# A change to a kernel

A Trainium2 kernel in raw Bass for eight cores. Each change is traced through the code before it is run; then its result is given, and at the end why.

## The inputs

From the reference program:

~~~python
kernel_name = 'mk_prb_d1_jaxref_2048_4ddb0f'
~~~

The reference program's inputs, by name, type and shape, before any split over the cores:

~~~text
L0_attn_x: float32 [4, 4096, 2048]
L0_attn_Wq: float32 [2048, 2048]
L0_attn_Wk: float32 [2048, 2048]
L0_attn_Wv: float32 [2048, 2048]
L0_attn_Wgk1: float32 [2048, 16]
L0_attn_Wgk2: float32 [16, 2048]
L0_attn_bgk2: float32 [2048]
L0_attn_Wg: float32 [2048, 2048]
L0_attn_gnorm_w: float32 [128]
L0_attn_Wo: float32 [2048, 2048]
L0_ffn_Wr: float32 [2048, 8]
L0_ffn_Wg: float32 [8, 2048, 1408]
L0_ffn_Wu: float32 [8, 2048, 1408]
L0_ffn_Wd: float32 [8, 1408, 2048]
L0_ffn_Sg: float32 [2048, 5632]
L0_ffn_Su: float32 [2048, 5632]
L0_ffn_Sd: float32 [5632, 2048]
L0_ffn_Wsg: float32 [2048, 1]
~~~

## The kernel

This version passes the check below. Parts that the changes do not touch are left out, as marked.

~~~python
import numpy as np
from contextlib import ExitStack
import ml_dtypes
import concourse.bass as bass
import concourse.mybir as mybir
from concourse.bass_utils import run_bass_kernel_spmd
F32 = mybir.dt.float32
BF16 = mybir.dt.bfloat16
I32 = mybir.dt.int32
AF = mybir.ActivationFunctionType
ALU = mybir.AluOpType
T = 2048
D = 2048
H = 16
# ... lines 15 to 17 left out
NT = T // 128
F = 1408
FB = F // 128
FS = 5632
NE = 8
NSH = FS // 128
TS = 256
NX = 23
SLOTS = NX * TS
NBLK = H + NSH
SKIP = float(1 << 20)
EPS = 1e-5
LNSCALE = float(np.log(np.float32(128.0) ** np.float32(-0.5)))
SQ128 = float(np.sqrt(np.float32(128.0)))
CZ, CEPS, CE128, CONE, CLN = 0, 1, 2, 3, 4
# ... lines 33 to 39 stand in the diff
        self.eng, self.sem, self.n, self.last = eng, sem, {}, None
    def settle(self):
        if self.last:
            self.eng.wait_ge(*self.last)
    def done(self, inst, sem=None):
        sem = sem or self.sem
        self.n[sem.name] = self.n.get(sem.name, 0) + 1
        self.last = (sem, self.n[sem.name])
        return inst.then_inc(sem, 1)
class Groups:
    def __init__(self, kinds, by_v, by_s):
        self.at = {g: i for i, g in enumerate(kinds)}
# ... lines 52 to 59 left out
def pre_groups():
    out = [("v", -1, tb) for tb in range(NT)] + [("z", 0, q) for q in range(4)]
# ... lines 62 to 79 left out
def build_nc():
# ... lines 81 to 103 left out
    wfin_h = din("wfin", (4, 128, NBLK * 512))
# ... lines 105 to 121 left out
    xio = np.arange(NX, dtype=np.float32)[None, :].repeat(128, 0)
# ... lines 123 to 141 left out
    og_st = [sem("og_st0"), sem("og_st1")]
    rt_sub, rt_exp = sem("rt_sub"), sem("rt_exp")
    ffg_full, ffu_full, ffs_done, ffh_done = sem("ffg_full"), sem("ffu_full"), sem("ffs_done"), sem("ffh_done")
# ... lines 145 to 150 left out
    ed_ld = sem("ed_ld")
    eg_full, eu_full, es_done, eh_done = sem("eg_full"), sem("eu_full"), sem("es_done"), sem("eh_done")
    ed_full, eo_done, yo_st = sem("ed_full"), sem("eo_done"), [sem("yo_st0"), sem("yo_st1")]
    wf_ld = [[sem(f"wf_ld{i}_{c}") for c in range(6)] for i in range(2)]
    act_ld, xr_ld = [sem(f"act_ld{i}") for i in range(3)], [sem(f"xr_ld{i}") for i in range(3)]
    yg_ld = [sem(f"yg_ld{i}") for i in range(3)]
    fa_full, fb_full, fa_add, fb_add, f_y = sem("fa_full"), sem("fb_full"), sem("fa_add"), sem("fb_add"), sem("f_y")
# ... lines 158 to 165 left out
    idx_w = sbl("idx_w", (128, NX * FB), I32)
    idx_gu = [sbl(f"idx_gu{i}", (128, NX * FB), I32) for i in range(2)]
# ... lines 168 to 186 left out
    sb = on(rs0)
    xt = [sb("xt0", (128, D), F32), sb("xt1", (128, D), F32)]
    sb = on(rsI)
# ... lines 190 to 192 left out
    sb = on(rsX)
# ... lines 194 to 197 left out
    sb = on(rsP)
# ... lines 199 to 208 left out
    sb = on(rsFF)
# ... lines 210 to 212 left out
    sb = on(rsLN)
# ... lines 214 to 228 left out
    blk8 = sb("blk8", (128, 8), F32)
    end8 = sb("end8", (128, 8), F32)
    pre8 = sb("pre8", (128, (NT + 1) * 8), F32)
    slot2 = sb("slot2", (128, NT * 2), F32)
    xiota = sb("xiota", (128, NX), F32)
    ex = sb("ex", (128, NX), F32)
    rowb = sb("rowb", (128, FB), F32)
    same = sb("same", (128, NX), F32)
    rsLN.close()
    sb = on(rs1)
    wring = [sb(f"wring{i}", (128, KB * 128), BF16) for i in range(3)]
    zal, zmG = xt
# ... lines 241 to 247 stand in the diff
    qh = sb("qh", (128, T), BF16)
    khn = sb("khn", (128, T), BF16)
    Sf = sb("Sf", (128, 128), F32)
    sqtr = sb("sqtr", (128, 128), F32)
    sscol = sb("sscol", (128, 16), F32)
    rstdall = sb("rstdall", (128, 16), F32)
    sb = on(rsAT)
    xd = [sb(f"xd{i}", (128, D), BF16) for i in range(2)]
    sgT = sb("sgT", (128, T), BF16)
    atball = sb("atball", (128, T), BF16)
    SbfAll = sb("SbfAll", (128, NCH * 128), BF16)
    oscp = [sb(f"oscp{i}", (128, 1024), BF16) for i in range(2)]
# ... lines 260 to 265 left out
    sb = on(rsW)
    eguw = [sb(f"eguw{i}", (128, 2 * KB * 128), BF16) for i in range(FB)]
    edw = sb("edw", (128, FB * D), BF16)
# ... lines 269 to 274 left out
    sb = on(rsB)
    wfin = [sb("wfin0", (128, NBLK * 512), BF16)]
    actl = [sb("actl0", (128, NBLK * 128), BF16)]
    wfin.append(sb("wfin1", (128, NBLK * 512), BF16))
# ... lines 279 to 293 left out
    with ExitStack() as p:
        ps_pj = ps_ff + [p.enter_context(nc.psum_tensor(f"ps_pj{i}", [128, 512], F32)) for i in range(NPJ - 2)]
# ... lines 296 to 303 left out
        ps_xg = [p.enter_context(nc.psum_tensor(f"ps_xg{i}", [128, 512], F32)) for i in range(2)]
        ps_xu = [p.enter_context(nc.psum_tensor(f"ps_xu{i}", [128, 512], F32)) for i in range(2)]
    ps_xd = ps_ff
    with ExitStack() as p:
        ps_fa = [p.enter_context(nc.psum_tensor(f"ps_fa{i}", [128, 512], F32)) for i in range(3)]
        ps_fb = [p.enter_context(nc.psum_tensor(f"ps_fb{i}", [128, 512], F32)) for i in range(3)]
    GR = [Groups(pre_groups(), "zk", "v"), Groups(seg_groups(), "zkq", "gv")]
    def su_at(h, r):
        return 12 * h + r
    def tp_at(h, r):
        return 6 * h + r
    W_ORDER = [("k", 0), ("v", 0)] + [(kind, h + (kind in "kv")) for h in range(H) for kind in "qgkv"
# ... lines 316 to 321 stand in the diff
        2: [(wr9_rdy, 1), (LN[0]["cpv"], NT), (LN[0]["cps"], NT), (z1_rdy, 1)],
        3: [(XP["s_full"], H), (XP["s_in"], H), (XP["e"], H)],
        4: [(LN[1]["lg"], NT), (LN[1]["lcp"], 2 * NT), (LN[1]["lo"], NT), (LN[1]["cps"], 2 * NT)],
        5: [(cnt_full, 1), (rt_done, 1), (rt_exp, 1)],
        8: [(ffu_full, NQ), (ffh_done, NQ), (ffs_done, NQ), (SG["tp_free"], 6 * H), (SG["su_free"], 12 * H)],
        9: [(ed_full, 8 * NX), (eo_done, 8 * NX), (eh_done, FB * NX)],
    }
    def phase_wait(eng, n):
        for full, value in PHASE_END[n]:
            eng.wait_ge(full, value)
    def pe_hi(t, k, i):
        L, ps = LN[k], (ps_hi, ps_hs)[k]
# ... lines 334 to 345 left out
    def pe_lo(t, i):
        L = LN[1]
# ... lines 348 to 356 left out
    def pe_logits(t, i):
        L = LN[1]
# ... lines 359 to 393 left out
    def pe_xv(t, key, hg, tb):
        o = pe_xpj(t, GR[0].at[key])
        for kb in range(KB):
            off = kb * T + tb * 128
# ... lines 398 to 419 left out
    def pe_prefix(t):
        t.wait_ge(XP["v_ld"][0], 16)
        for tb in range(NT):
            pe_xv(t, ("v", -1, tb), 0, tb)
# ... lines 424 to 479 left out
    def pe_oT(t, h, i):
        t.wait_ge(SG["su_free"], su_at(h, 8 + 2 * i + 1) + 1)
        pe_tp(t, tp_at(h, 4 + i), oscp[i], 0)
    def pe_U(t, h, r):
        m = su_at(h, r)
# ... lines 485 to 487 left out
        for c in range(4 * r, 4 * r + 4):
            part = slice(c * 128, (c + 1) * 128)
            last = t.matmul(su[m % 2][:, (c % 4) * 128:(c % 4 + 1) * 128], khn[:, part], vnat[:, part],
                            start=True, stop=True)
        last.then_inc(SG["su_full"], 1)
    def pe_A(t, h, b):
        m = su_at(h, 4 + b)
        t.wait_ge(SG["pv"], GR[1].v[GR[1].at[("q", h, b)]])
        t.wait_ge(SG["su_free"], m - 1)
        for c in range(4 * b, 4 * b + 4):
            part = slice(c * 128, (c + 1) * 128)
            last = t.matmul(su[m % 2][:, (c % 4) * 128:(c % 4 + 1) * 128], kh[:, part], qh[:, part],
                            start=True, stop=True)
        last.then_inc(SG["su_full"], 1)
    def pe_O(t, h, b):
        m = su_at(h, 8 + b)
        t.wait_ge(SG["su_free"], max(m - 1, su_at(h, 4 + b) + 1))
        t.wait_ge(SG["state"], NCH * h + 4 * b + 4)
        for c in range(4 * b, 4 * b + 4):
            part = slice(c * 128, (c + 1) * 128)
            o = su[m % 2][:, (c % 4) * 128:(c % 4 + 1) * 128]
            t.matmul(o, atball[:, part], vnat[:, part], start=True, stop=False)
            last = t.matmul(o, qh[:, part], SbfAll[:, part], start=False, stop=True)
        last.then_inc(SG["su_full"], 1)
    def pe_head(t, h):
        def ff(i):
            if i < NHQ[h]:
                pe_ffn(t, HEADQ[h] + i)
# ... lines 516 to 542 left out
        ff(6)
        pe_O(t, h, 2)
        ff(7)
        pe_oT(t, h, 0)
        pe_O(t, h, 3)
        ff(8)
        pe_proj(t, "k", h + 1, 0)
        pe_oT(t, h, 1)
        for q in range(1, 4):
            pe_proj(t, "k", h + 1, q)
        for q in range(4):
            pe_proj(t, "v", h + 1, q)
# ... lines 555 to 561 stand in the diff
            last = t.matmul(ps_ff[0][:, :], wguB[u % 2][:, kb * 128:(kb + 1) * 128],
                            xnT[:, kb * T + q * 512: kb * T + (q + 1) * 512], start=(kb == 0), stop=(kb == KB - 1))
        last.then_inc(ffg_full, 1)
        t.wait_ge(ffh_done, n)
        for kb in range(KB):
            last = t.matmul(ps_ff[1][:, :], wguB[u % 2][:, (KB + kb) * 128:(KB + kb + 1) * 128],
                            xnT[:, kb * T + q * 512: kb * T + (q + 1) * 512], start=(kb == 0), stop=(kb == KB - 1))
        last.then_inc(ffu_full, 1)
        return last
    def pe_xt(t, x):
        t.wait_ge(xg_ld[x % 2], 16 * (x // 2 + 1))
        for r in range(4):
# ... lines 574 to 582 left out
    def pe_gu(t, x):
        t.wait_ge(xtr_free, 4 * (x + 1))
        for fb in range(FB):
            r = FB * x + fb
            t.wait_ge(egu_ld[fb], 32 * (x + 1))
            for which, (full, free) in enumerate(((eg_full, es_done), (eu_full, eh_done))):
# ... lines 589 to 596 left out
    def pe_dn(t, x):
        t.wait_ge(eh_done, FB * (x + 1))
        t.wait_ge(ed_ld, 16 * FB * (x + 1))
        for g in range(8 * x, 8 * x + 8):
            sub, dc = (g % 8) // 4, g % 4
            if g >= 2:
                t.wait_ge(eo_done, g - 1)
            for fb in range(FB):
                last = t.matmul(ps_xd[g % 2][:, :], hx[x % 2][:, fb * TS + sub * 128: fb * TS + (sub + 1) * 128],
                                edw[:, fb * D + dc * 512: fb * D + (dc + 1) * 512],
                                start=(fb == 0), stop=(fb == FB - 1))
            last.then_inc(ed_full, 1)
    def tensor_program(t):
# ... lines 610 to 615 left out
            if i and i % 4 == 0:
                t.wait_ge(rt_ld, 80)
                t.wait_ge(LN[0]["cpv"], i)
                t.wait_ge(LN[0]["cps"], i)
                last = pe_z1(t, 0, i // 4 - 1)
        last.then_inc(z1_full, 1)
        phase_wait(t, 2)
        pe_prefix(t)
        phase_wait(t, 3)
        for i in range(NT + 1):
            if i < NT:
                pe_hi(t, 1, i)
# ... lines 628 to 640 stand in the diff
            last = pe_z1(t, 1, n)
        last.then_inc(z1_full, 1)
        pe_ffn(t, RT_Q)
        pe_ffn(t, RT_Q + 1)
        t.wait_ge(z1_rdy, 2)
        for q in range(4):
            pe_z(t, 0, q)
        for n in range(RT_Q + 2, RT_Q + Z1_Q):
            pe_ffn(t, n)
        for kind in "kv":
            for q in range(4):
                pe_proj(t, kind, 0, q)
        for h in range(H):
            pe_head(t, h)
        phase_wait(t, 8)
        pe_xt(t, 0)
        for x in range(NX):
            pe_gu(t, x)
            if x + 1 < NX:
                pe_xt(t, x + 1)
            pe_dn(t, x)
        phase_wait(t, 9)
        for g in range(4 * NT):
            dc, tb = g // NT, g % NT
# ... lines 665 to 668 left out
            for b in range(NBLK):
                if tb == 0 and b % 10 == 0:
                    t.wait_ge(wf_ld[dc % 2][b // 10], 16 * (dc // 2 + 1))
                o, first, final = (ps_fa, 0, H - 1) if b < H else (ps_fb, H, NBLK - 1)
                last = t.matmul(o[g % 3][:, :], actl[g % 3][:, b * 128:(b + 1) * 128],
                                wfin[dc % 2][:, b * 512:(b + 1) * 512], start=(b == first), stop=(b == final))
                if b == final:
                    last.then_inc(fa_full if b < H else fb_full, 1)
# ... lines 677 to 687 left out
    def ve_ln_pre(v, dv):
        L = LN[0]
# ... lines 690 to 706 left out
                LN[1]["nm"])
    def ve_ln_seg(v, dv):
        L = LN[1]
        ve_stats(v, dv, 1, 0)
        ve_xnf(v, dv, 0)
        for i in range(NT):
            if i + 1 < NT:
                ve_stats(v, dv, 1, i + 1)
            v.wait_ge(L["hi"], i + 1)
            if i >= 2:
                v.wait_ge(L["ltr"], 2 * (i - 1))
            dv.settle()
# ... lines 719 to 724 stand in the diff
        return ps[:, :].rearrange("p (k m) -> p k m", k=8)
    def ve_z1(v, dv, k):
        dv.settle()
        dv.done(v.memset(z1b[0:32, :], 1.0))
        v.wait_ge(z1_full, k + 1)
        dv.settle()
        dv.done(v.tensor_copy(z1b[0:16, :], ps_z1[k][0:16, :]), z1_rdy)
    def ve_xz(v, dv, h, q):
        g = GR[0].at[("z", h, q)]
        ps, part = ps_pj[g % NPJ], slice(q * 512, (q + 1) * 512)
        v.wait_ge(XP["full"], g + 1)
        if h:
            v.wait_ge(XP["e"], h)
        dv.settle()
        dv.done(v.tensor_scalar_min(zmGp[:, part], ps[:, :], 0.0))
        dv.settle()
        dv.done(v.scalar_tensor_tensor(zalp[:, part], zmGp[:, part], -2.0, ps[:, :], ALU.mult, ALU.add), XP["pv"])
    def ve_xk(v, dv, h, q):
        g, part = GR[0].at[("k", h, q)], slice(q * 512, (q + 1) * 512)
# ... lines 744 to 747 left out
        dv.done(v.tensor_tensor(kwp[:, part], ps_pj[g % NPJ][:, :], Ep[:, part], ALU.mult), XP["pv"])
    def ve_xscan(v, dv, h):
        v.wait_ge(XP["ln"], h + 1)
        for s4 in range(4):
            part = slice(s4 * 512, (s4 + 1) * 512)
            init = 0.0 if s4 == 0 else zmGp[:, s4 * 512 - 1: s4 * 512]
            dv.settle()
            dv.done(v.tensor_tensor_scan(zmGp[:, part], zmGp[:, part], zalp[:, part], init, ALU.add, ALU.subtract))
# ... lines 756 to 771 left out
    def ve_z(v, dv, h, q):
        if h >= H:
            return
        g, part = GR[1].at[("z", h, q)], slice(q * 512, (q + 1) * 512)
# ... lines 776 to 780 left out
        dv.done(v.tensor_scalar_min(zmG[:, part], ps[:, :], 0.0))
        dv.settle()
        dv.done(v.scalar_tensor_tensor(zal[:, part], zmG[:, part], -2.0, ps[:, :], ALU.mult, ALU.add), SG["pv"])
    def ve_scan(v, dv, h):
        if h >= H:
            return
        v.wait_ge(SG["ln"], h + 1)
        for s4 in range(4):
            part = slice(s4 * 512, (s4 + 1) * 512)
            init = 0.0 if s4 == 0 else zmG[:, s4 * 512 - 1: s4 * 512]
            dv.settle()
            dv.done(v.tensor_tensor_scan(zmG[:, part], zmG[:, part], zal[:, part], init, ALU.add, ALU.subtract))
# ... lines 793 to 798 stand in the diff
        dv.done(v.tensor_tensor(G3, G3, Rg[:, :].rearrange("p (c o) -> p c o", o=1).to_broadcast([128, NCH, 128]),
                                ALU.subtract), SG["col"])
    def ve_mul(v, dv, kind, h, q, out, e):
        if h >= H:
            return
        g, part = GR[1].at[(kind, h, q)], slice(q * 512, (q + 1) * 512)
        v.wait_ge(SG["e"], h + 1)
        v.wait_ge(SG["full"], g + 1)
        dv.done(v.tensor_tensor(out[:, part], pj[g % 2][:, :], e[:, part], ALU.mult), SG["pv"])
    def ve_tp(v, dv, n, out, i):
# ... lines 809 to 815 stand in the diff
            prev = Sf[:, :] if c else S_in[:, h * DH:(h + 1) * DH]
            dv.settle()
            dv.done(v.tensor_scalar_mul(SbfAll[:, c * 128:(c + 1) * 128], prev, Rc[:, c:c + 1]), SG["state"])
            dv.done(v.scalar_tensor_tensor(Sf[:, :], prev, Rc[:, c:c + 1],
                                           su[m % 2][:, (c % 4) * 128:(c % 4 + 1) * 128], ALU.mult, ALU.add),
                    SG["su_free"] if c % 4 == 3 else None)
    def ve_mask(v, dv, h, b):
        m = su_at(h, 4 + b)
        v.wait_ge(SG["su_full"], m + 1)
        mask = triu_s[:, :].rearrange("p (o m) -> p o m", o=1).to_broadcast([128, 4, 128])
        dv.done(v.tensor_tensor(atball[:, b * 512:(b + 1) * 512].rearrange("p (c m) -> p c m", c=4),
                                su[m % 2][:, :].rearrange("p (c m) -> p c m", c=4), mask, ALU.mult), SG["su_free"])
    def ve_osc(v, dv, h, b):
        m = su_at(h, 8 + b)
# ... lines 830 to 833 left out
    def ve_og(v, dv, h, i):
# ... lines 835 to 837 left out
        if h:
            v.wait_ge(og_st[i], 16 * h)
        dv.done(v.scalar_tensor_tensor(ogh[i][:, :], tp[n % 2][:, :], gnorm_c[:, 0:1],
                                       sgT[:, i * 1024:(i + 1) * 1024], ALU.mult, ALU.mult), SG["tp_free"])
    def ve_head(v, dv, h):
        def ff(i):
            if i < NHQ[h]:
                ve_ffn(v, dv, HEADQ[h] + i)
# ... lines 846 to 848 left out
        ve_z(v, dv, h + 1, 0)
        ve_mul(v, dv, "q", h, 0, qh, E1)
        ve_z(v, dv, h + 1, 1)
        ve_tp(v, dv, tp_at(h, 2), khn, 0)
        ve_mul(v, dv, "q", h, 1, qh, E1)
        ve_z(v, dv, h + 1, 2)
        ff(1)
        ve_tp(v, dv, tp_at(h, 3), khn, 1)
        ve_mul(v, dv, "q", h, 2, qh, E1)
        ve_z(v, dv, h + 1, 3)
        ve_P(v, dv, h, 0)
# ... lines 860 to 869 stand in the diff
        ve_osc(v, dv, h, 0)
        ff(5)
        ve_osc(v, dv, h, 1)
        ff(6)
        ve_osc(v, dv, h, 2)
        ff(7)
        ve_og(v, dv, h, 0)
        ve_osc(v, dv, h, 3)
        ff(8)
        ve_mul(v, dv, "k", h + 1, 0, kh, E2)
        ve_og(v, dv, h, 1)
        for q in range(1, 4):
            ve_mul(v, dv, "k", h + 1, q, kh, E2)
# ... lines 883 to 889 stand in the diff
            v.wait_ge(ffh_st[u % 2], 16 * (u // 2))
        dv.settle()
        dv.done(v.tensor_tensor(hsbF[u % 2][:, q * 512:(q + 1) * 512], ps_ff[1][:, :], sgilF[:, :],
                                ALU.mult), ffh_done)
    def ve_xt(v, dv, x):
        for r in range(4):
            n = 4 * x + r
            v.wait_ge(xtr_full, n + 1)
            if r == 0 and x >= 2:
                v.wait_ge(eu_full, FB * (x - 1))
            dst = xgT[x % 2][:, :].rearrange("p (k m) -> p k m", k=KB)[
                :, (r % 2) * 8:(r % 2) * 8 + 8, (r // 2) * 128:(r // 2 + 1) * 128]
            dv.done(v.tensor_copy(dst, ps_xt[n % 2][:, :].rearrange("p (k m) -> p k m", k=8)), xtr_free)
    def ve_router(v, dv):
        op = dv.done
        dv.settle()
        op(v.tensor_copy(lg_n[:, :], ps_lg[:, 0:NT * 9]))
        dv.settle()
        op(v.tensor_copy(m1v[:, :], lg_n[:, 0::9]))
        for e in range(1, 8):
            dv.settle()
            op(v.tensor_tensor(m1v[:, :], m1v[:, :], lg_n[:, e::9], ALU.max))
        dv.settle()
# ... lines 913 to 920 stand in the diff
        op(v.reciprocal(sgate_n[:, :], sgate_n[:, :]))
        op(v.tensor_copy(s1_n[:, :], es_n[:, 0::9]))
# ... lines 923 to 935 stand in the diff
                dv.settle()
                op(v.tensor_tensor(rank_n[:, a::9], rank_n[:, a::9], m1v[:, :], ALU.add))
                op(v.tensor_tensor(rank_n[:, b::9], rank_n[:, b::9], m1v[:, :], ALU.subtract))
        dv.settle()
        rank3 = rank_n[:, :].rearrange("p (t e) -> p t e", e=9)[:, :, 0:8]
        es3 = es_n[:, :].rearrange("p (t e) -> p t e", e=9)[:, :, 0:8]
        def v3(a):
            return a.rearrange("p (t e) -> p t e", e=8)
        m0, m1, slot, w8, tmp8 = (r[:, :] for r in r8)
        op(v.memset(ones_b[:, :], 1.0))
        op(v.tensor_single_scalar(v3(m0), rank3, 0.0, ALU.is_equal))
        op(v.tensor_single_scalar(v3(m1), rank3, 1.0, ALU.is_equal))
        op(v.reciprocal(s1_n[:, :], s1_n[:, :]))
        op(v.memset(blk8[:, :], 0.0))
        dv.settle()
# ... lines 951 to 957 stand in the diff
        for j in range(T // TS):
            dv.settle()
            op(v.scalar_tensor_tensor(blk8[:, :], n8[:, :], float(TS * j), blk8[:, :], ALU.is_gt, ALU.add))
        dv.settle()
        op(v.tensor_copy(end8[:, :], blk8[:, :]))
        for e in range(1, 8):
            dv.settle()
            op(v.tensor_tensor(end8[:, e:e + 1], end8[:, e:e + 1], end8[:, e - 1:e], ALU.add))
        dv.settle()
        op(v.tensor_tensor(pre8[:, 0:8], end8[:, :], blk8[:, :], ALU.subtract))
        dv.settle()
        op(v.tensor_scalar_mul(pre8[:, 0:8], pre8[:, 0:8], float(TS)))
        for i in range(NT):
# ... lines 971 to 977 stand in the diff
            for src, dst in ((slot, slot2), (w8, gate2)):
                dv.settle()
                op(v.tensor_tensor(tmp8, m, src, ALU.mult))
                dv.settle()
# ... lines 982 to 994 stand in the diff
        op(v.tensor_scalar_mul(same[:, :], same[:, :], SKIP))
        dv.settle()
        op(v.scalar_tensor_tensor(ex[:, :], ex[:, :], float(F), same[:, :], ALU.mult, ALU.add))
        dv.settle()
        for fb in range(FB):
            op(v.tensor_scalar(idx_w[:, fb::FB], ex[:, :], rowb[:, fb:fb + 1], None, ALU.add))
        dv.settle()
        for i in range(2):
            op(v.tensor_scalar(idx_gu[i][:, :], idx_w[:, :], 2.0, float(i), ALU.mult, ALU.add),
               rt_done if i == 1 else None)
    def vector_program(v):
        dv = Own(v, v_own)
# ... lines 1007 to 1024 left out
        phase_wait(v, 2)
        ve_prefix(v, dv)
        phase_wait(v, 3)
        ve_ln_seg(v, dv)
        phase_wait(v, 4)
        ve_router(v, dv)
        phase_wait(v, 5)
        ve_z1(v, dv, 1)
        ve_ffn(v, dv, RT_Q)
        ve_ffn(v, dv, RT_Q + 1)
        for q in range(4):
            ve_z(v, dv, 0, q)
        ve_scan(v, dv, 0)
        for n in range(RT_Q + 2, RT_Q + Z1_Q):
            ve_ffn(v, dv, n)
# ... lines 1040 to 1043 left out
        phase_wait(v, 8)
        ve_xt(v, dv, 0)
        for x in range(NX):
# ... lines 1047 to 1054 left out
            if x + 1 < NX:
                ve_xt(v, dv, x + 1)
        phase_wait(v, 9)
        for g in range(4 * NT):
            tb = g % NT
# ... lines 1060 to 1066 left out
            for j in range(2):
                dv.settle()
                dv.done(v.scalar_tensor_tensor(f, yg[g % 3][:, j * 512:(j + 1) * 512],
                                               gate2[:, 2 * tb + j:2 * tb + j + 1], f, ALU.mult, ALU.add))
            v.wait_ge(fb_full, g + 1)
            dv.settle()
            dv.done(v.scalar_tensor_tensor(f, ps_fb[g % 3][:, :], sgate_n[:, tb:tb + 1], f, ALU.mult, ALU.add), fb_add)
    def sc_rs(s, sc, k, i):
# ... lines 1075 to 1079 left out
        sc.done(s.activation(m[:, 2:3], m[:, 2:3], AF.Exp, scale=-0.5), LN[k]["rs"])
    def sc_ln_pre(s, sc):
        L = LN[0]
        for i in range(NT + 1):
            if i < NT:
# ... lines 1085 to 1089 left out
                sc.done(s.activation(xhi[i % 2][:, :], xt4[i % 4][:, :], AF.Identity, bias=m[:, 3:4],
                                     scale=m[:, 2:3]), L["hi"])
# ... lines 1092 to 1094 left out
    def sc_hi_seg(s, sc, i):
        L = LN[1]
# ... lines 1097 to 1102 left out
    def sc_lo_evac(s, sc, i):
        L = LN[1]
# ... lines 1105 to 1108 left out
            sc.done(s.copy(loT[i % 2][:, half * 1024:(half + 1) * 1024], ps_lo[half][:, :]), L["lcp"])
    def sc_ln_seg(s, sc):
        L = LN[1]
        sc_rs(s, sc, 1, 0)
        sc_hi_seg(s, sc, 0)
        for i in range(NT):
            if i + 1 < NT:
                sc_rs(s, sc, 1, i + 1)
            for half in range(2):
                s.wait_ge(L["tr"], 2 * i + half + 1)
                sc.done(s.copy(xnT_half(i, half), ps_half(ps_hs[half])), L["cps"])
            if i:
# ... lines 1121 to 1127 stand in the diff
        if hg >= 2:
            s.wait_ge(XP["s_full"], 4 * (hg - 1))
        sc.done(s.copy(vnat4[hg % 2][:, tb * 512:(tb + 1) * 512], ps_pj[g % NPJ][:, :]), XP["ps"])
    def sc_xln(s, sc, h):
        s.wait_ge(XP["pv"], GR[0].v[GR[0].at[("z", h, 3)]])
        sc.settle()
        sc.done(s.activation(zalp[:, :], zalp[:, :], AF.Exp, scale=-1.0))
        sc.settle()
        sc.done(s.activation(zalp[:, :], zalp[:, :], AF.Ln, bias=cols[:, CONE:CONE + 1]), XP["ln"])
    def sc_xe(s, sc, h):
        s.wait_ge(XP["col"], h + 1)
        sc.settle()
        sc.done(s.activation(Ep[:, :], zmGp[:, :], AF.Exp, scale=-1.0 / 16.0, bias=gtot[:, :]), XP["e"])
    def sc_prefix(s, sc):
        for tb in range(NT):
            sc_xv(s, sc, ("v", -1, tb), 0, tb)
# ... lines 1144 to 1155 left out
                    sc.done(s.copy(kwn[:, j * 1024:(j + 1) * 1024], ps_kt[j][:, :]), XP["kn"])
                if j == 2 and h + 1 < H:
                    sc_xe(s, sc, h + 1)
    def sc_ln(s, sc, h):
        if h >= H:
            return
        s.wait_ge(SG["pv"], GR[1].v[GR[1].at[("z", h, 3)]])
        sc.settle()
        sc.done(s.activation(zal[:, :], zal[:, :], AF.Exp, scale=-1.0))
        sc.settle()
        sc.done(s.activation(zal[:, :], zal[:, :], AF.Ln, bias=cols[:, CONE:CONE + 1]), SG["ln"])
    def sc_e(s, sc, h):
# ... lines 1168 to 1174 stand in the diff
        g = GR[1].at[("g", h, q)]
        s.wait_ge(SG["full"], g + 1)
        if h:
            s.wait_ge(SG["tp_free"], tp_at(h - 1, 5) + 1)
        sc.done(s.activation(sgT[:, q * 512:(q + 1) * 512], pj[g % 2][:, :], AF.Silu), SG["ps"])
    def sc_v(s, sc, h, q):
        if h >= H:
            return
        g = GR[1].at[("v", h, q)]
        s.wait_ge(SG["full"], g + 1)
        sc.done(s.copy(vT[:, q * 512:(q + 1) * 512], pj[g % 2][:, :]), SG["ps"])
    def sc_sq(s, sc, h, b):
        m = su_at(h, 8 + b)
# ... lines 1188 to 1192 left out
                                 accum_out=sscol[:, j:j + 1]))
        r = rstdall[:, b * 4:b * 4 + 4]
        sc.settle()
        sc.done(s.activation(r, sscol[:, b * 4:b * 4 + 4], AF.Ln, bias=cols[:, CE128:CE128 + 1]))
        sc.settle()
        sc.done(s.activation(r, r, AF.Exp, scale=-0.5), og_rs)
    def sc_head(s, sc, h):
        def ff(i):
            if i < NHQ[h]:
                sc_ffn(s, sc, HEADQ[h] + i)
        ff(0)
        ff(1)
# ... lines 1205 to 1212 stand in the diff
            sc_sq(s, sc, h, b)
            ff(5 + b)
        sc_sq(s, sc, h, 3)
        ff(8)
        for q in range(4):
            sc_v(s, sc, h + 1, q)
        ff(9)
        ff(10)
    def sc_ffn(s, sc, n):
        s.wait_ge(ffg_full, n + 1)
        if n:
            s.wait_ge(ffh_done, n)
        sc.settle()
        sc.done(s.activation(sgilF[:, :], ps_ff[0][:, :], AF.Silu), ffs_done)
    def scalar_program(s):
        sc = Own(s, s_own)
        s.wait_ge(cols_rdy, 1)
        sc_ln_pre(s, sc)
        phase_wait(s, 2)
        sc_prefix(s, sc)
# ... lines 1233 to 1245 stand in the diff
        sc_ffn(s, sc, RT_Q + 1)
        sc_ln(s, sc, 0)
        for n in range(RT_Q + 2, RT_Q + Z1_Q):
            sc_ffn(s, sc, n)
        sc_e(s, sc, 0)
        for q in range(4):
            sc_v(s, sc, 0, q)
        for h in range(H):
            sc_head(s, sc, h)
        phase_wait(s, 8)
        for x in range(NX):
            for fb in range(FB):
# ... lines 1258 to 1262 left out
            for g in range(8 * x, 8 * x + 8):
                b, dc = (g // 4) % 2, g % 4
                s.wait_ge(ed_full, g + 1)
                if x and dc == 0:
                    s.wait_ge(yo_st[b], 64 * x)
                sc.done(s.copy(yo[b][:, dc * 512:(dc + 1) * 512], ps_xd[g % 2][:, :]), eo_done)
    def gp_w(g, kind, h):
        if h >= H:
            return
        w = W_AT[(kind, h)]
        if w >= 3:
            g.wait_ge(SG["full"], GR[1].at[W_ORDER[w - 3] + (3,)] + 1)
# ... lines 1275 to 1287 stand in the diff
        for m in range(n0, min(n1, NCONV)):
            rows = slice(m * 256, (m + 1) * 256)
            g.dma_start(ed_hbm[rows, :], ewd_h[rows, :]).then_inc(conv, 16)
    def gp_dispatch(g, tb):
        g.wait_ge(sc_ld[tb % 2], 16 * (tb // 2 + 1))
# ... lines 1293 to 1298 stand in the diff
        last_half = g.alloc_register("last_half")
        g.reg_mov(last_half, 2 * NE * F - 1)
        g.dma_start(wrf[:, :].rearrange("p (kb e) -> p kb e", kb=KB),
                    wr_h.rearrange("(kb p) e -> p kb e", p=128)).then_inc(rt_ld, 16)
        g.dma_start(wsgT[:, :], wsg_h.rearrange("(kb p) o -> kb (p o)", p=128)).then_inc(rt_ld, 16)
        g.dma_start(wgk1_b[:, :].rearrange("p (kb e) -> p kb e", kb=KB),
                    wgk1_h.rearrange("(kb p) e -> p kb e", p=128)).then_inc(rt_ld, 16)
        g.dma_start(wgk2_b[0:16, :], wgk2_h).then_inc(rt_ld, 16)
        g.dma_start(wgk2_b[16:17, :], bgk2_h.rearrange("(o d) -> o d", o=1)).then_inc(rt_ld, 16)
        g.wait_ge(LN[0]["hi"], 6)
        for hg in range(2):
            g.dma_start(wv4[hg][:, :], wv4_h[hg, :, :]).then_inc(XP["v_ld"][hg], 16)
        for h in range(3):
            g.dma_start(wkr[h][:, :], wk_h[h, :, :]).then_inc(XP["w_ld"][h], 16)
        for h in range(H):
            if h in (0, 4):
                hg = 2 + h // 4
                g.wait_ge(XP["full"], GR[0].at[("v", 4 * (hg - 2) - 1, 3) if hg > 2 else ("v", -1, NT - 1)] + 1)
                g.dma_start(wv4[hg % 2][:, :], wv4_h[hg, :, :]).then_inc(XP["v_ld"][hg % 2], 16)
            gp_conv(g, CONV_P * h, CONV_P * (h + 1))
# ... lines 1319 to 1325 stand in the diff
        gp_w(g, "k", 0)
        gp_w(g, "v", 0)
        gp_ffn(g, RT_Q, RT_Q + Z1_Q)
        g.wait_ge(xn_st, 16 * NT)
        for h in range(H):
            gp_w(g, "q", h)
            gp_w(g, "g", h)
            gp_ffn(g, HEADQ[h], HEADQ[h] + 2)
            gp_w(g, "k", h + 1)
            gp_dispatch(g, h)
            gp_conv(g, CONV_P * H + CONV_S * h, CONV_P * H + CONV_S * h + 1)
            gp_ffn(g, HEADQ[h] + 2, HEADQ[h] + 5)
            gp_w(g, "v", h + 1)
            gp_ffn(g, HEADQ[h] + 5, HEADQ[h] + 8)
            gp_conv(g, CONV_P * H + CONV_S * h + 1, CONV_P * H + CONV_S * h + 2)
            gp_ffn(g, HEADQ[h] + 8, HEADQ[h + 1])
        phase_wait(g, 8)
        g.wait_ge(ffh_st[0], 16 * (NU // 2))
        g.wait_ge(ffh_st[1], 16 * (NU // 2))
        for x in range(NX):
            for fb in range(FB):
                r = FB * x + fb
                if x:
                    g.wait_ge(eu_full, r - FB + 1)
                for i in range(2):
                    g.indirect_dma_start(eguw[fb][:, i * KB * 128:(i + 1) * KB * 128], None, egu_h[:, :],
                                         bass.IndirectOffsetOnAxis(ap=idx_gu[i][:, r:r + 1], axis=0),
                                         bounds_check=last_half, oob_is_err=False).then_inc(egu_ld[fb], 16)
            if x == 0:
                g.wait_ge(conv, 16 * NCONV)
            else:
                g.wait_ge(ed_full, 8 * x)
            for fb in range(FB):
                r = FB * x + fb
                g.indirect_dma_start(edw[:, fb * D:(fb + 1) * D], None, ed_hbm[:, :],
                                     bass.IndirectOffsetOnAxis(ap=idx_w[:, r:r + 1], axis=0),
                                     bounds_check=last_row, oob_is_err=False).then_inc(ed_ld, 16)
# ... lines 1363 to 1380 stand in the diff
                g.indirect_dma_start(yg[q % 3][:, j * 512:(j + 1) * 512], None, yo_hbm[dc][:, :],
                                     bass.IndirectOffsetOnAxis(ap=idx_s[:, 2 * tb + j:2 * tb + j + 1], axis=0)
                                     ).then_inc(yg_ld[q % 3], 16)
    def sy_ln(y, k, src):
        L = LN[k]
        for i in range(NT):
            nb = len(xts[k])
            if i >= nb:
                y.wait_ge((L["hi"], L["nm"])[k], i - nb + 1)
            y.dma_start(xts[k][i % nb][:, :], src[i * 128:(i + 1) * 128, :]).then_inc(L["x_ld"][i % nb], 16)
            if k and i:
                sy_xn(y, i - 1)
        if k:
            sy_xn(y, NT - 1)
    def sy_xn(y, i):
        y.wait_ge(LN[1]["hi"], i + 1)
# ... lines 1397 to 1404 stand in the diff
    def sy_xd(y, tb):
        if tb >= NT:
            return
        if tb >= 2:
            y.wait_ge(sc_st, 32 * (tb - 1))
        y.dma_start(xd[tb % 2][:, :], xn_hbm[tb * 128:(tb + 1) * 128, :]).then_inc(sc_ld[tb % 2], 16)
    def sy_og(y, h, i):
        y.wait_ge(SG["tp_free"], tp_at(h, 4 + i) + 1)
        y.dma_start(act_hbm[8 * i:8 * i + 8, :, h, :].rearrange("t p m -> p t m"),
                    ogh[i][:, :].rearrange("p (t m) -> p t m", t=8)).then_inc(og_st[i], 16)
    def sy_act(y, g):
        y.dma_start(actl[g % 3][:, :].rearrange("p (b m) -> p b m", b=NBLK),
                    act_hbm[g % NT, :, :, :]).then_inc(act_ld[g % 3], 16)
    def sync_program(y):
        y.dma_start(eye_fs[:, :], eye_f_c).then_inc(const_ld, 16)
        y.dma_start(eye_bs[:, :], eye_b_c).then_inc(const_ld, 16)
        y.dma_start(triu_s[:, :], triu_c).then_inc(const_ld, 16)
        y.dma_start(zeros_s[:, :], zeros_c).then_inc(const_ld, 16)
        y.dma_start(cols[:, CZ:CZ + 1], zcol_h).then_inc(const_ld, 16)
        y.dma_start(gnorm_c[:, 0:1], gnw_h.rearrange("(p o) -> p o", o=1)).then_inc(gnorm_ld, 16)
        sy_ln(y, 0, xpre)
        for i in range(SLOTS // 128):
            y.dma_start(xg_hbm[i * 128:(i + 1) * 128, :].rearrange("p (a d) -> p a d", a=2),
                        zeros_s[:, :].rearrange("p (o d) -> p o d", o=1).to_broadcast([128, 2, 512]).bitcast(BF16)
# ... lines 1429 to 1435 stand in the diff
        y.dma_start(rowb[:, :], rowb_c).then_inc(rk_ld, 16)
        sy_ffn(y, 0, RT_Q)
        phase_wait(y, 5)
        y.wait_ge(xn_st, 16 * NT)
        sy_xd(y, 0)
        sy_ffn(y, RT_Q, RT_Q + Z1_Q)
        for h in range(H):
            sy_xd(y, h + 1)
            sy_ffn(y, HEADQ[h], HEADQ[h] + 8)
            sy_og(y, h, 0)
            sy_ffn(y, HEADQ[h] + 8, HEADQ[h] + 9)
            sy_og(y, h, 1)
            sy_ffn(y, HEADQ[h] + 9, HEADQ[h + 1])
        phase_wait(y, 8)
        y.wait_ge(sc_st, 32 * NT)
        for b in range(2):
            y.wait_ge(og_st[b], 16 * H)
            y.wait_ge(ffh_st[b], 16 * (NU // 2))
        for x in range(NX + 1):
            if x < NX:
# ... lines 1456 to 1460 left out
            if x == NX:
                y.wait_ge(eu_full, FB * NX)
                sy_act(y, 0)
            if x:
                for b in range(2):
                    y.wait_ge(eo_done, 8 * (x - 1) + 4 * b + 4)
                    r0 = (x - 1) * TS + b * 128
                    for dc in range(4):
                        y.dma_start(yo_hbm[dc][r0:r0 + 128, :],
                                    yo[b][:, dc * 512:(dc + 1) * 512]).then_inc(yo_st[b], 16)
        phase_wait(y, 9)
        for b in range(2):
            y.wait_ge(yo_st[b], 64 * NX)
        for g in range(4 * NT + 2):
            dc, tb = g // NT, g % NT
            if g < 4 * NT:
                if g >= 3:
                    y.wait_ge(fb_full, g - 2)
# ... lines 1479 to 1482 left out
                y.dma_start(xr[g % 3][:, :],
                            xseg[tb * 128:(tb + 1) * 128, dc * 512:(dc + 1) * 512]).then_inc(xr_ld[g % 3], 16)
# ... lines 1485 to 1511 left out
def kernel(**inputs):
    x = np.ascontiguousarray(np.asarray(inputs["L0_attn_x"], dtype=np.float32))
    B, L, _ = x.shape
# ... lines 1515 to 1526 left out
    base = {
# ... lines 1528 to 1542 left out
        "wfin": np.ascontiguousarray(fin.reshape(NBLK, 128, 4, 512).transpose(2, 1, 0, 3)).reshape(4, 128, NBLK * 512),
# ... lines 1544 to 1558 left out
~~~

## The check

Each version is built for the chip and then run in the instruction-level simulator with its race detector on. The run must end, and the outputs must be finite and agree with the reference within bounds. A version can fail by a data race, a semaphore race, a deadlock, NaN or inf, wrong values, a read of memory that it has not written, or a refusal by the build. The simulator fills memory that was never written with NaN and refuses most reads of bytes that still belong to an earlier tile.

## Change 1, to the kernel above

~~~diff
--- before.py
+++ after.py
@@ -33,7 +33,7 @@
 NU = NSH
 NQ = 4 * NU
 CONV_P, CONV_S = 1, 2
-RT_Q, Z1_Q = 12, 4
+LN_Q, RT_Q, Z1_Q = 8, 20, 4
 NPJ = 5
 class Own:
     def __init__(self, eng, sem):
@@ -241,7 +241,7 @@
     vT = sb("vT", (128, T), BF16)
     vnat = sb("vnat", (128, T), BF16)
     Rg = sb("Rg", (128, 16), F32)
-    Rc = sb("Rc", (128, 16), F32)
+    Rc2 = [sb("Rc0", (128, 16), F32), sb("Rc1", (128, 16), F32)]
     E1 = sb("E1", (128, T), BF16)
     E2 = sb("E2", (128, T), BF16)
     kh = sb("kh", (128, T), BF16)
@@ -316,6 +316,9 @@
                                       if h + (kind in "kv") < H]
     W_AT = {w: i for i, w in enumerate(W_ORDER)}
     W_H = {"q": wq_h, "k": wk_h, "v": wv_h, "g": wgate_h}
+    FQ = [(n % 2, n // 2) if n < LN_Q else (n // 4, n % 4) for n in range(NQ)]
+    UFIRST = {u: n for n, (u, q) in enumerate(FQ) if q == 0}
+    ULAST = {u: n for n, (u, q) in enumerate(FQ) if q == 3}
     NHQ = [(NQ - RT_Q - Z1_Q) // H + (h < (NQ - RT_Q - Z1_Q) % H) for h in range(H)]
     HEADQ = [RT_Q + Z1_Q + sum(NHQ[:h]) for h in range(H + 1)]
     PHASE_END = {
@@ -555,7 +558,7 @@
         ff(9)
         ff(10)
     def pe_ffn(t, n):
-        u, q = n // 4, n % 4
+        u, q = FQ[n]
         t.wait_ge(ff_ld[u % 2], 16 * (u // 2 + 1))
         t.wait_ge(ffs_done, n)
         for kb in range(KB):
@@ -628,13 +631,16 @@
             if i:
                 pe_lo(t, i - 1)
                 pe_logits(t, i - 1)
+            if i >= 4 and i % 2 == 0:
+                pe_ffn(t, i // 2 - 2)
+        pe_ffn(t, LN_Q - 1)
         phase_wait(t, 4)
-        for n in range(9):
+        for n in range(LN_Q, 17):
             pe_ffn(t, n)
         t.wait_ge(sel_rdy, 1)
         t.matmul(ps_cnt[:, 0:NT * 8], tri_b[:, :], sel_b[:, :], start=True, stop=True)
         t.matmul(ps_cnt[:, NT * 8:2 * NT * 8], ones_b[:, :], sel_b[:, :], start=True, stop=True).then_inc(cnt_full, 1)
-        for n in range(9, RT_Q):
+        for n in range(17, RT_Q):
             pe_ffn(t, n)
         phase_wait(t, 5)
         for n in range(4):
@@ -719,6 +725,10 @@
             dv.done(v.tensor_tensor(xlo[i % 2][:, :], xnf[:, :], xhi[i % 2][:, :], ALU.subtract), L["lo"])
             if i + 1 < NT:
                 ve_xnf(v, dv, i + 1)
+            if i >= 5 and i % 2 == 1:
+                ve_ffn(v, dv, i // 2 - 2)
+        ve_ffn(v, dv, LN_Q - 2)
+        ve_ffn(v, dv, LN_Q - 1)
     def xnT_half(i, half):
         return xnT[:, :].rearrange("p (k m) -> p k m", k=KB)[:, half * 8:half * 8 + 8, i * 128:(i + 1) * 128]
     def ps_half(ps):
@@ -793,6 +803,7 @@
         dv.settle()
         dv.done(v.tensor_copy(Rg[:, :], zmG[:, 63::128]))
         dv.settle()
+        Rc = Rc2[h % 2]
         dv.done(v.tensor_copy(Rc[:, 0:1], Rg[:, 0:1]))
         dv.done(v.tensor_tensor(Rc[:, 1:16], Rg[:, 1:16], Rg[:, 0:15], ALU.subtract))
         G3 = zmG[:, :].rearrange("p (c m) -> p c m", c=NCH)
@@ -809,7 +820,7 @@
         v.wait_ge(SG["tp_full"], n + 1)
         dv.done(v.tensor_copy(out[:, i * 1024:(i + 1) * 1024], tp[n % 2][:, :]), SG["tp_free"])
     def ve_P(v, dv, h, r):
-        m = su_at(h, r)
+        m, Rc = su_at(h, r), Rc2[h % 2]
         v.wait_ge(SG["e"], h + 1)
         v.wait_ge(SG["su_full"], m + 1)
         for c in range(4 * r, 4 * r + 4):
@@ -860,10 +871,10 @@
         ve_mul(v, dv, "q", h, 3, qh, E1)
         ve_P(v, dv, h, 1)
         ff(2)
+        ve_scan(v, dv, h + 1)
         ve_P(v, dv, h, 2)
         ff(3)
         ve_P(v, dv, h, 3)
-        ve_scan(v, dv, h + 1)
         ff(4)
         for b in range(4):
             ve_mask(v, dv, h, b)
@@ -883,7 +894,7 @@
         ff(9)
         ff(10)
     def ve_ffn(v, dv, n):
-        u, q = n // 4, n % 4
+        u, q = FQ[n]
         v.wait_ge(ffs_done, n + 1)
         v.wait_ge(ffu_full, n + 1)
         if q == 0 and u >= 2:
@@ -913,8 +924,8 @@
         for i in range(NT):
             op(v.tensor_scalar_sub(es_n[:, i * 9:i * 9 + 9], lg_n[:, i * 9:i * 9 + 9], m1v[:, i:i + 1]),
                rt_sub if i == NT - 1 else None)
-        ve_ffn(v, dv, 0)
-        ve_ffn(v, dv, 1)
+        ve_ffn(v, dv, 8)
+        ve_ffn(v, dv, 9)
         v.wait_ge(rt_exp, 1)
         op(v.tensor_scalar_add(sgate_n[:, :], sgate_n[:, :], 1.0))
         dv.settle()
@@ -923,13 +934,13 @@
         for e in range(1, 8):
             dv.settle()
             op(v.tensor_tensor(s1_n[:, :], s1_n[:, :], es_n[:, e::9], ALU.add))
-        ve_ffn(v, dv, 2)
+        ve_ffn(v, dv, 10)
         v.wait_ge(rk_ld, 64)
         dv.settle()
         op(v.tensor_copy(rank_n[:, :], rk_init[:, :]))
         for a in range(8):
             if a in (1, 2, 3, 4, 5):
-                ve_ffn(v, dv, 2 + a)
+                ve_ffn(v, dv, 10 + a)
             for b in range(a + 1, 8):
                 dv.settle()
                 op(v.tensor_tensor(m1v[:, :], es_n[:, b::9], es_n[:, a::9], ALU.is_gt))
@@ -951,7 +962,7 @@
         op(v.tensor_tensor(sel_b[:, :], m0, m1, ALU.add), sel_rdy)
         for e in range(8):
             op(v.tensor_tensor(w8[:, e::8], es_n[:, e::9], s1_n[:, :], ALU.mult))
-        ve_ffn(v, dv, 8)
+        ve_ffn(v, dv, 16)
         v.wait_ge(cnt_full, 1)
         cum, tot = ps_cnt[:, 0:NT * 8], ps_cnt[:, NT * 8:2 * NT * 8]
         op(v.tensor_reduce(n8[:, :], tot.rearrange("p (t e) -> p e t", e=8), mybir.AxisListType.X, ALU.add))
@@ -971,7 +982,7 @@
             dv.settle()
             op(v.tensor_tensor(pre8[:, (i + 1) * 8:(i + 2) * 8], pre8[:, i * 8:(i + 1) * 8],
                                tot[:, i * 8:(i + 1) * 8], ALU.add))
-        ve_ffn(v, dv, 9)
+        ve_ffn(v, dv, 17)
         dv.settle()
         op(v.tensor_tensor(slot, cum, pre8[:, 0:NT * 8], ALU.add))
         for which, m in enumerate((m0, m1)):
@@ -982,13 +993,13 @@
                 op(v.tensor_reduce(dst[:, which::2], v3(tmp8), mybir.AxisListType.X, ALU.add))
         dv.settle()
         op(v.tensor_copy(idx_s[:, :], slot2[:, :]))
-        ve_ffn(v, dv, 10)
+        ve_ffn(v, dv, 18)
         op(v.memset(ex[:, :], 0.0))
         for e in range(7):
             dv.settle()
             op(v.scalar_tensor_tensor(ex[:, :], xiota[:, :], end8[:, e:e + 1], ex[:, :], ALU.is_ge, ALU.add))
         dv.settle()
-        ve_ffn(v, dv, 11)
+        ve_ffn(v, dv, 19)
         op(v.memset(same[:, 0:1], 0.0))
         op(v.tensor_tensor(same[:, 1:NX], ex[:, 1:NX], ex[:, 0:NX - 1], ALU.is_equal))
         dv.settle()
@@ -1121,7 +1132,11 @@
                 sc_lo_evac(s, sc, i - 1)
             if i + 1 < NT:
                 sc_hi_seg(s, sc, i + 1)
+            if i >= 4 and i % 2 == 0:
+                sc_ffn(s, sc, i // 2 - 2)
         sc_lo_evac(s, sc, NT - 1)
+        sc_ffn(s, sc, LN_Q - 2)
+        sc_ffn(s, sc, LN_Q - 1)
     def sc_xv(s, sc, key, hg, tb):
         g = GR[0].at[key]
         s.wait_ge(XP["full"], g + 1)
@@ -1168,7 +1183,7 @@
         if h >= H:
             return
         s.wait_ge(SG["col"], h + 1)
-        sc.done(s.activation(Rc[:, :], Rc[:, :], AF.Exp, scale=1.0 / 16.0))
+        sc.done(s.activation(Rc2[h % 2][:, :], Rc2[h % 2][:, :], AF.Exp, scale=1.0 / 16.0))
         sc.done(s.activation(E2[:, :], zmG[:, :], AF.Exp, scale=-1.0 / 16.0))
         sc.done(s.activation(E1[:, :], zmG[:, :], AF.Exp, scale=1.0 / 16.0, bias=cols[:, CLN:CLN + 1]), SG["e"])
     def sc_g(s, sc, h, q):
@@ -1205,8 +1220,8 @@
         sc_ln(s, sc, h + 1)
         ff(2)
         ff(3)
+        sc_e(s, sc, h + 1)
         ff(4)
-        sc_e(s, sc, h + 1)
         for q in range(4):
             sc_g(s, sc, h, q)
         for b in range(3):
@@ -1233,13 +1248,13 @@
         phase_wait(s, 3)
         sc_ln_seg(s, sc)
         phase_wait(s, 4)
-        sc_ffn(s, sc, 0)
-        sc_ffn(s, sc, 1)
+        sc_ffn(s, sc, LN_Q)
+        sc_ffn(s, sc, LN_Q + 1)
         s.wait_ge(rt_sub, 1)
         sc.settle()
         sc.done(s.activation(es_n[:, :], es_n[:, :], AF.Exp))
         sc.done(s.activation(sgate_n[:, :], lg_n[:, 8::9], AF.Exp, scale=-1.0), rt_exp)
-        for n in range(2, RT_Q):
+        for n in range(LN_Q + 2, RT_Q):
             sc_ffn(s, sc, n)
         phase_wait(s, 5)
         sc_ffn(s, sc, RT_Q)
@@ -1275,13 +1290,13 @@
         g.dma_start(wring[w % 3][:, :], W_H[kind][h, :, :]).then_inc(SG["w_ld"][w % 3], 16)
     def gp_ffn(g, n0, n1):
         for n in range(n0, n1):
-            if n % 4 == 0:
-                u = n // 4
+            u, q = FQ[n]
+            if q == 0:
                 for ul in ((0, 1) if u == 0 else (u + 1,)):
                     if ul >= NU:
                         continue
                     if ul >= 2:
-                        g.wait_ge(ffu_full, 4 * (ul - 1))
+                        g.wait_ge(ffu_full, ULAST[ul - 2] + 1)
                     g.dma_start(wguB[ul % 2][:, :], sgu_h[ul, :, :]).then_inc(ff_ld[ul % 2], 16)
     NCONV = NE * FB // 2
     def gp_conv(g, n0, n1):
@@ -1293,6 +1308,9 @@
         for j in range(2):
             g.indirect_dma_start(xg_hbm[:, :], bass.IndirectOffsetOnAxis(ap=idx_s[:, 2 * tb + j:2 * tb + j + 1], axis=0),
                                  xd[tb % 2][:, :], None).then_inc(sc_st, 16)
+    def gp_wfin(g, d, c):
+        part = slice(c * 5120, (c + 1) * 5120)
+        g.dma_start(wfin[d % 2][:, part], wfin_h[d, :, part]).then_inc(wf_ld[d % 2][c], 16)
     def gpsimd_program(g):
         last_row = g.alloc_register("last_row")
         g.reg_mov(last_row, NE * F - 1)
@@ -1319,7 +1337,7 @@
             if h + 3 < H:
                 g.wait_ge(XP["full"], GR[0].at[("k", h, 3)] + 1)
                 g.dma_start(wkr[h % 3][:, :], wk_h[h + 3, :, :]).then_inc(XP["w_ld"][h % 3], 16)
-        phase_wait(g, 4)
+        phase_wait(g, 3)
         gp_ffn(g, 0, RT_Q)
         phase_wait(g, 5)
         g.wait_ge(zf_st, 16 * 46)
@@ -1363,18 +1381,16 @@
         g.wait_ge(eu_full, FB * NX)
         for q in range(4 * NT):
             dc, tb = q // NT, q % NT
-            if tb == 0:
-                for d in ((0, 1) if dc == 0 else (dc + 1,)):
-                    if d < 4:
-                        if d == 1:
-                            phase_wait(g, 9)
-                            g.wait_ge(yo_st[0], 64 * NX)
-                            g.wait_ge(yo_st[1], 64 * NX)
-                        if d >= 2:
-                            g.wait_ge(fb_full, NT * (d - 1))
-                        for c in range(6):
-                            cols10 = slice(c * 5120, (c + 1) * 5120)
-                            g.dma_start(wfin[d % 2][:, cols10], wfin_h[d, :, cols10]).then_inc(wf_ld[d % 2][c], 16)
+            if q == 0:
+                for c in range(6):
+                    gp_wfin(g, 0, c)
+                phase_wait(g, 9)
+                g.wait_ge(yo_st[0], 64 * NX)
+                g.wait_ge(yo_st[1], 64 * NX)
+            if dc < 3 and tb < 12 and tb % 2 == 0:
+                if dc and tb == 0:
+                    g.wait_ge(fb_full, NT * dc)
+                gp_wfin(g, dc + 1, tb // 2)
             if q >= 3:
                 g.wait_ge(fb_add, q - 2)
             for j in range(2):
@@ -1397,8 +1413,8 @@
         y.dma_start(xn_hbm[i * 128:(i + 1) * 128, :], xhi[i % 2][:, :]).then_inc(xn_st, 16)
     def sy_ffn(y, n0, n1):
         for n in range(n0, n1):
-            if n % 4 == 3:
-                u = n // 4
+            u, q = FQ[n]
+            if q == 3:
                 y.wait_ge(ffh_done, n + 1)
                 y.dma_start(act_hbm[:, :, H + u, :].rearrange("t p m -> p t m"),
                             hsbF[u % 2][:, :].rearrange("p (t m) -> p t m", t=NT)).then_inc(ffh_st[u % 2], 16)
@@ -1429,7 +1445,7 @@
                         ).then_inc(zf_st, 16)
         y.wait_ge(LN[0]["hi"], NT)
         sy_ln(y, 1, xseg)
-        phase_wait(y, 4)
+        phase_wait(y, 3)
         y.dma_start(rk_init[:, :], rank0_c).then_inc(rk_ld, 16)
         y.dma_start(tri_b[:, :], tri_c).then_inc(rk_ld, 16)
         y.dma_start(xiota[:, :], xiota_c).then_inc(rk_ld, 16)
~~~

### Trace

1. Hunks in order.
- Constants: `LN_Q, RT_Q, Z1_Q = 8, 20, 4`.
- `Rc` becomes `Rc2`, two (128, 16) F32 tiles, 64 bytes more per partition.
- New tables `FQ`, `UFIRST`, `ULAST`.
- `pe_ffn`, `ve_ffn`, `gp_ffn`, `sy_ffn` take (u, q) from `FQ`; they touch wguB, ps_ff, hsbF, ff_ld, ffg_full, ffu_full, ffh_st.
- The tensor, vector and scalar LN loops gain quarters 0..7; the router quarters shift by 8.
- `ve_scan`, `ve_P`, `sc_e` use `Rc2[h % 2]`; `ve_scan(h+1)` moves before `ve_P(h,2)`, `sc_e(h+1)` before `ff(4)`.
- gpsimd and sync wait for phase 3 instead of 4 before the FFN loads and the rank constants.
- `wfin` loads are spread over tb (wf_ld, fb_full).

2. `FQ`: n=0 gives (0,0), 1 (1,0), 2 (0,1), 6 (0,3), 7 (1,3), 8 (2,0), 175 (43,3). Units 0 and 1 are covered once each, and from n=8 the old numbering holds. `ULAST[0]`=6, `ULAST[1]`=7, `ULAST[u]`=4u+3 from u=2. `UFIRST` has no printed reader.

3. Is a wguB slot overwritten too early? gp_ffn at n=0 loads units 0 and 1. At n=1 (u=1, q=0) it loads unit 2 after `g.wait_ge(ffu_full, ULAST[ul - 2] + 1)` = 7, so quarter 6, the last of unit 0, is done. At n=8 unit 3 waits for 8. At n=20 unit 6 waits for 20. PE's `t.wait_ge(ff_ld[u % 2], 16 * (u // 2 + 1))` asks 16 for units 0 and 1 and 32 for 2 and 3. These agree.

4. hsbF: unit 0 fills slot 0 at n=0,2,4,6 and unit 1 fills slot 1 at n=1,3,5,7. sy_ffn stores at n=6 after ffh_done 7 and at n=7 after 8. Unit 2 starts at n=8 with `v.wait_ge(ffh_st[u % 2], 16 * (u // 2))` = 16, the store of unit 0. Closed.

5. Does each engine issue 0..7 in the LN phase exactly once? PE: i=4 gives 0, i=6 gives 1, i=16 gives 6 (the range is NT + 1 = 17), then `pe_ffn(t, LN_Q - 1)`. Vector: i=5 gives 0, i=15 gives 5, then 6 and 7. Scalar: i=4 gives 0, i=14 gives 5, then 6 and 7. All agree.

6. Can these cross-waits lock? First trip: PE i=4 issues the gate of 0 and, with ffh_done 0, the up matmuls. Scalar i=4 issues `sc_hi_seg(s, sc, 5)` before sc_ffn(0), so vector i=5 has its `L["hi"]` of 6, writes xlo, does ve_xnf(6), then ve_ffn(0). PE i=6 needs that xlo before `pe_ffn(1)`, whose up half waits for ffh_done 1; both come from vector i=5. Middle: vector i=7 needs hi 8, which scalar i=6 issues before sc_ffn(1). Last: PE i=16 does pe_lo(15) and the logits; scalar's `sc_lo_evac(s, sc, NT - 1)` precedes its quarter 6, and ve_ffn(5) ended vector's i=15. Then 6 and 7 go PE, scalar, vector. No cycle in the printed waits.

7. Is xnT complete for quarter q when PE reads it? pe_ffn has no `L["cps"]` wait of its own. Quarter n=0 reads tiles 0..3, so it needs cps 8. Scalar evacuates `ps_half(ps_hs[half])`, a buffer indexed by half alone, so reusing it in pe_hi(4) requires cps 8 first; likewise 16 at i=8 for q=1 and 24 at i=12 for q=2. For q=3 at i=16 there is no pe_hi; the ordering must come from pe_lo(15) or pe_logits(15). The logits need tile 15's lo evacuation, which scalar issues after both of that tile's cps copies, and the Trainium skill's TensorE page says the ScalarE queue is strict FIFO. The waits inside pe_hi, pe_lo and pe_logits are left out; the printed lines make the needed order natural and show no violation.

8. Same-engine settle in the vector loop: ve_xnf(i+1) is followed by ve_ffn, which settles before its write and leaves `last` on ffh_done. The next `dv.settle()` therefore covers both, as `Own.n` counts per semaphore name. The scalar's sc_ffn settles likewise.

9. Does starting FFN loads at phase 3 hit live bytes? `on(rsFF)` precedes `on(rsLN)`, and FFN already runs beside the router tensors of rsLN, so these two are separately live. Prefix readers end by `(XP["s_full"], H), (XP["s_in"], H), (XP["e"], H)`. rk_init, tri_b, xiota and rowb are loaded under the same wait, and xiota and rowb stand in rsLN. ps_ff precedes the extra banks of ps_pj, whose users are covered by phase 3; its allocation beside ps_hs and ps_lo is left out. Nothing printed shows an overlap.

10. Router counts: PE runs 8..16, then waits for sel_rdy, then 17..19. Vector runs 8, 9, 10, then 10+a = 11..15, then 16 before `v.wait_ge(cnt_full, 1)`, then 17, 18, 19. Scalar runs 8, 9, exp, 10..19. Vector's rt_sub precedes its quarter 8, and scalar's wait for it follows 9, as before with an offset of 8.

11. Head quotas: 176 - 24 = 152, so NHQ is 10 for h<8 and 9 after; HEADQ[8]=104 and HEADQ[16]=176. For h≥8 unit starts fall on odd indices too. At index 1 gp_ffn waits for ff(0) before `gp_w(g, "k", h + 1)`, which PE needs only after ff(8). At index 7 sync waits for ff(7), which PE and vector issue before the first og. At index 8 the wait precedes only og 1, after ff(8). `sy_ffn(y, HEADQ[h] + 9, HEADQ[h + 1])` is empty for 9. No cycle.

12. Scan moved up: does ve_scan(h+1) damage head h? It writes zmG, Rg and `Rc2[(h+1) % 2]`; `ve_P(h,2)` and `(h,3)` read `Rc2[h % 2]`, the other tile. sc_e(h+1) rewrites E1 and E2 after `SG["col"]` = h+2; the last E1 read, `ve_mul(v, dv, "q", h, 3, qh, E1)`, precedes the scan on vector, and E2 was read for k of head h in the previous head. zmG's readers in sc_e(h) ended with SG["e"] = h+1, which ve_mul waited for. The previous user of the other Rc tile, ve_P(h-1), is earlier on vector.

13. Could the move lock? Scan waits for `SG["ln"]` = h+2; scalar's sc_ln(h+1) comes before its ff(2) and needs only ve_z(h+1), already issued. Vector's ff(2) needs scalar's ff(2), after sc_ln. sc_e(h+1) follows scalar's ff(3), needing PE's ff(3) gate, and waits for the scan alone. Closed.

14. wfin: 60·512 = 30720 = 6·5120. dc=0 loads d=1 at tb=0,2,..,10, after phase 9 and yo_st. At dc=1, `g.wait_ge(fb_full, NT * dc)` = 16 frees wfin[0]; at dc=2, 32 frees wfin[1]. PE asks 16 for d=0,1 and 32 for d=2,3, one load each. All gathers through q=16dc-1 are issued before that fb_full wait, and chunk 5 is issued at tb=10 under fb_add 16dc+7, all before the next column block. Closed.

15. The riskiest new access is pe_ffn's read of xnT at i=16; it rests on the tile-15 evacuation ordered ahead of the logits by `sc_lo_evac(s, sc, NT - 1)`, with the PE wait unprinted. The Rc rewrite is closed by `Rc2[h % 2]`. No fault follows from the printed lines, so the forecast is a pass, with left-out region aliasing as the remaining doubt.

Verdict before the run: it passes the check (chance of passing: 83 in 100).

### Result

The version failed with a data race.

~~~text
RaceCondition: Single-core race (core 0)
WRITE(edw) without proper synchronization with prior op READ(ogh1) that updates og_st1 to 256, but this WRITE only waited on og_st1 >= 240. Both are SDMA packets (numbered per (queue, engine) ring, over the whole run, in the order their producers registered them): prior is packets on HWDGE queue of SP (qSPDynamicHW) engines 0,1,2,3,4,5,6,7,8,9,10,11,12,13,14,15 (#195 on engine 0); current is packets on SWDGE queue 0 (qPoolDynamic) engines 0,1,2,3,4,5,6,7,8,9,10,11,12,13,14,15 (#236 on engine 0): different DMA queues, and nothing but a waited semaphore orders packets across queues. Remedy: wait [cut]
Prior Instruction I-46882 :  SP DMACopy out=[dt.bfloat16@act_scr_set+7866240:[[7680, 128], [983040, 8], [1, 128]]] in=[dt.bfloat16@ogh1_set:[[1024, 128], [128, 8], [1, 128]]] queue=qSPDynamicHW mode=Copy oob_is_err=True cce_op=AluOpType.bypass single_packet=False ant_dge_precooked=True  update:S[og_st1]+=16
Current Instruction I-45200 :  PL DMACopy out=[dt.bfloat16@edw_set+10240:[[22528, 128], [1, 2048]]] in=[dt.bfloat16@ed_scr_set:[[2048, 11264], [1, 2048]], dt.int32@idx_w_set+5:[[253, 128], [1, 1]], R[Pool_last_row]] queue=qPoolDynamic mode=Copy oob_is_err=False cce_op=AluOpType.bypass single_packet=False ant_dge_precooked=False  update:S[ed_ld]+=16
~~~

## Trying a fix

On core 0 the gather into `edw` on the Pool queue (element offset 10240, so `fb` 5) overwrites bytes that the last SP store still reads from `ogh1`. That store takes `og_st1` to 256; the write has only 240 ordered before it. The remedy text is cut. gpsimd waits for `ffh_st` at phase 8, not for `og_st`. With `RT_Q` 12, head 15 had ten quarters: unit 43's store at index 9 followed `sy_og(y, h, 1)` on the same rings, so its count covered the earlier read. `RT_Q` 20 gives head 15 nine quarters, 167 to 175; quarter 175 is index 8, and its store now precedes that `sy_og`. gpsimd must wait for `og_st[1]` at 16 * H before its gathers. `og_st[0]` is mended alike, since only store order covers it. Sync waits for both already.

~~~diff
--- before.py
+++ after.py
@@ -1361,4 +1361,6 @@
         g.wait_ge(ffh_st[0], 16 * (NU // 2))
         g.wait_ge(ffh_st[1], 16 * (NU // 2))
+        g.wait_ge(og_st[0], 16 * H)
+        g.wait_ge(og_st[1], 16 * H)
         for x in range(NX):
             for fb in range(FB):
~~~

Each `og_st` semaphore gains 16 in each of 16 heads, so 256 is reached and means that every read of `ogh` has ended before the expert loads begin. The stores need only `tp_free` and earlier sync work, none of it after gpsimd's phase 8, so no cycle arises. No space is added. The remaining risk is a second fault in the expert or final phase that the race hid, mainly in the spread `wfin` loads, whose printed waits look complete. Chance of passing: 88 in 100.

The patched version passed the check.

The run confirms that the race on `edw` is gone and that nothing behind it fails the check; the patched version was not run on a chip. The patch cures the fault and takes back no part of the change. The `og_st[0]` line adds a wait for stores already covered, and no run tested either line alone. The `eguw` gathers now also wait for the last og store; the message names only `edw`.

## Why change 1 failed

The deciding rule is both the message's and the Trainium skill's DMA page: nothing but a waited completion semaphore orders DMAs across queues. Within one ring, a later packet's write comes after an earlier packet's read. That is why the wait for the last FFN store protected these bytes before the change, without a direct wait on `og_st[1]`. The entry `(SG["tp_free"], 6 * H)` of phase 8 shows that `ve_og` wrote the tile, not that the store had read it.

A chip could therefore store gathered weights as attention output; this was not run.

The trace in hindsight. Step 11 stopped short. It worked out the new head lengths and wrote that `sy_ffn(y, HEADQ[h] + 9, HEADQ[h + 1])` "is empty for 9", then asked only about cycles. It treated the place of an FFN store before or after og 1 as a matter of deadlock alone.

Following the last head would have shown og 1 as SP's last store of the segment. Between `phase_wait(g, 8)` and the gathers, Pool's printed waits for SP stores name only ffh_st[0] and ffh_st[1], while the wait for `og_st[b]` at `16 * H` stands in sync's program alone. That contrast shows that Pool's cover for og 1 came from store order.

Step 9 asked about live bytes at phase 3, but no step asked the same at phase 8, where Pool begins writing `eguw` and `edw`. Step 15's "No fault follows from the printed lines" falls with this. The counts recomputed in steps 2, 5, 11 and 14 hold.

To carry over. When a change redistributes work over loop trips, recheck which DMA is now issued last on its queue before a buffer region is reused. A wait on another store's semaphore covered this read only while that store came later on the same queue and engines.
